# A change to a kernel

A Trainium2 kernel in raw Bass. Each change is traced through the code before it is run; then its result is given, and at the end why.

## The reference

~~~python
import numpy as np
import jax
import jax.numpy as jnp
def _softmax(x, axis=-1):
    return jax.nn.softmax(x, axis=axis)
def _gelu(x):
    return jax.nn.gelu(x, approximate=True)
def _silu(x):
    return jax.nn.silu(x)
def _sigmoid(x):
    return jax.nn.sigmoid(x)
def _layernorm(x, axis=-1, eps=1e-05):
    m = jnp.mean(x, axis=axis, keepdims=True)
    v = jnp.var(x, axis=axis, keepdims=True)
    return (x - m) / jnp.sqrt(v + eps)
def _scatter_add(tgt, idx, src, axis=0):
    return tgt.at[idx].add(src)
def _segment_sum(src, seg, n):
    return jax.ops.segment_sum(src, seg, n)
kernel_name = 'mk_adj_preln_d1_adj_r2_a017d9'
def setup_inputs(seed: int=0):
    np.random.seed(seed)
    _w = jnp.asarray
    def _rec_inputs():
        import jax
        import jax.numpy as jnp
        _gk = jax.random.key(seed)
        x = -0.0002928 + 1 * jax.random.normal(jax.random.fold_in(_gk, 1), (8192, 256), jnp.float32)
        _w = (1.0 + jnp.arange(8192, dtype=jnp.float32)) ** (-0.5)
        _w = _w / _w.mean()
        _pij = jnp.clip(0.000244141 * _w[:, None] * _w[None, :], 0.0, 1.0)
        _a = jax.random.uniform(jax.random.fold_in(_gk, 2), (8192, 8192)) < _pij
        _a = jnp.logical_or(_a, jnp.eye(8192, dtype=bool))
        _af = _a.astype(jnp.float32)
        _af = _af * jax.random.uniform(jax.random.fold_in(_gk, 3), (8192, 8192), jnp.float32, 0.05, 1)
        adj = _af
        return (x, adj)
    x, adj = _rec_inputs()
    def _L0_gnn_setup():
        import jax, jax.numpy as jnp
        import numpy as np
        EPS = 1e-08
        key = jax.random.key(seed)
        k1, k2, k3, k4 = jax.random.split(key, 4)
        N, IN, OUT = (4096, 256, 256)
        x = jax.random.normal(k1, (N, IN), dtype=jnp.float32)
        adj = jax.random.uniform(k2, (N, N), dtype=jnp.float32)
        W = jax.random.normal(k3, (OUT, IN), dtype=jnp.float32) * (1.0 / np.sqrt(IN))
        b = jax.random.normal(k4, (OUT,), dtype=jnp.float32) * 0.01
        return {'x': x, 'adj': adj, 'W': W, 'b': b}
    _L0_gnn_all = _L0_gnn_setup()
    _L0_gnn_in = {k: v for k, v in _L0_gnn_all.items() if k in ('W', 'b')}
    del _L0_gnn_all
    return {'x': x, 'adj': adj, 'L0_gnn_W': _L0_gnn_in['W'], 'L0_gnn_b': _L0_gnn_in['b']}
def reference(x, adj, L0_gnn_W, L0_gnn_b):
    import jax
    import jax.numpy as jnp
    def _L0_gnn_ref(x, adj, W, b):
        import jax, jax.numpy as jnp
        import numpy as np
        EPS = 1e-08
        deg = adj.sum(axis=1)
        dis = (deg + EPS) ** (-0.5)
        a_norm = dis[:, None] * adj * dis[None, :]
        h = a_norm @ x
        return h @ W.T + b
    h = jnp.maximum(_layernorm(x, axis=-1), 0.0)
    x = x + _L0_gnn_ref(h, adj, L0_gnn_W, L0_gnn_b)
    return x
_drawn_inputs = setup_inputs
def setup_inputs(seed=0):
    import zlib
    import numpy as np
    out = dict(_drawn_inputs(seed))
    spreads = {}
    factors = {'L0_gnn_b': 7.393}
    for name, (base, spread) in spreads.items():
        noise = np.random.default_rng([zlib.crc32(name.encode()), seed]).standard_normal(out[name].shape)
        drawn = base * np.exp(spread * noise) if base else spread * noise
        out[name] = jnp.asarray(drawn.astype(out[name].dtype))
    for name, factor in factors.items():
        out[name] = (out[name] * factor).astype(out[name].dtype)
    return out
~~~

## The kernel

This version passes the check below.

~~~python
from contextlib import ExitStack
import concourse.bass as bass
from concourse import mybir
F32 = mybir.dt.float32
F32R = mybir.dt.float32r
ALU = mybir.AluOpType
ACT = mybir.ActivationFunctionType
AX_X = mybir.AxisListType.X
LN_EPS = 1e-5
DEG_EPS = 1e-8
def gnn_block_kernel(nc, x, adj, W, b, out, part_dram):
    N, FD = x.shape
    T = 128
    B = 32
    Q = T // B
    S = 4
    V = 2
    UC = 1024
    RUN = UC // Q
    M = UC // T
    NC = N // UC
    HC = 2
    G = S * HC
    NQ = N // (S * T)
    QP = NQ // NC
    FH = FD // T
    ONES = 2
    E = 3
    L_UNITS = QP * NC * (NC - 1) // 2 + QP * E
    UNITS = QP * NC * NC
    L_TURNS = NQ
    E_TURN = QP * (E - 1)
    assert QP == 2 and FH == 2 and NC == 8 and M == HC * 4 and NC // 2 == E + 1
    FIRST_M = NC
    D_UNITS = NC + QP * NC * (NC - 1) // 2
    def counted(eng, name, start):
        reg = eng.alloc_register(name)
        eng.reg_mov(reg, start)
        return reg
    adj_rows = adj.rearrange("(r p) c -> p r c", p=T)
    adj_blocks = adj.rearrange("(r i) (c a l) -> a i r c l", i=B, a=Q, l=RUN)
    x_rows = x.rearrange("(r p) f -> p r f", p=T)
    x_cols = x.rearrange("(c a m j) f -> c a j m f", a=Q, m=M, j=B)
    out_rows = out.rearrange("(r p) f -> p r f", p=T)
    with ExitStack() as ctx:
        def sb(name, shape, dt=F32):
            return ctx.enter_context(nc.sbuf_tensor(name, shape, dt))
        def pb(name, shape):
            return ctx.enter_context(nc.psum_tensor(name, shape, F32))
        def sem(name):
            return ctx.enter_context(nc.semaphore(name))
        hs = sb("hs", [T, NC * M, 2 * FD + ONES], F32R)
        mt = sb("mt", [T, S, UC])
        dt_ = sb("dt_", [T, S, UC])
        tt = sb("tt", [T, 2, UC])
        hi = sb("hi", [T, 4, 4 * T], F32R)
        lo = sb("lo", [T, 4, 4 * T], F32R)
        dsum = sb("dsum", [T, QP, S * NC])
        deg = sb("deg", [T, QP, S])
        z = sb("z", [T, Q, QP * S])
        nx = sb("nx", [T, M, FD])
        part = sb("part", [T, S, FD + ONES])
        b_bc = sb("b_bc", [T, FD])
        w_sb = sb("w_sb", [T, FH, FD])
        wT = sb("wT", [T, FH, FD])
        totT = sb("totT", [T, FH, T])
        ident = sb("ident", [T, T])
        same = sb("same", [T, T])
        zeros = sb("zeros", [T, T], F32R)
        stats = sb("stats", [T, M, 6])
        mv = sb("mv", [T, M, 2])
        vare = sb("vare", [T, M])
        rstd = sb("rstd", [T, M])
        dege = sb("dege", [T, QP * S])
        disq = sb("disq", [T, QP * S])
        mhalf = sb("mhalf", [T, QP * S])
        disx = sb("disx", [T, M])
        dis = sb("dis", [T, NQ * S])
        tot = dt_[:, 0, :].rearrange("p (s f) -> p s f", s=S)
        xb = [dt_[:, v, :].rearrange("p (s f) -> p s f", s=S) for v in (1, 3)]
        res = dt_[:, 2, :].rearrange("p (s f) -> p s f", s=S)
        acc = [pb(f"acc{s}", [T, 512]) for s in range(S)]
        fin_t = pb("fin_t", [T, 512])
        fin_o = pb("fin_o", [T, 512])
        dis_ps = pb("dis_ps", [T, 512])
        m_loaded = [sem(f"m_loaded{v}") for v in range(S // V)]
        p0_loaded = [sem(f"p0_loaded{s}") for s in range(S)]
        d_loaded = [sem(f"d_loaded{s}") for s in range(S)]
        tt_ready = sem("tt_ready")
        hi_ready = sem("hi_ready")
        lo_ready = sem("lo_ready")
        pieces_used = sem("pieces_used")
        p0_summed = sem("p0_summed")
        d_summed = sem("d_summed")
        quad_summed = sem("quad_summed")
        deg_ready = sem("deg_ready")
        dsum_clear = sem("dsum_clear")
        z_ready = sem("z_ready")
        spread_ready = sem("spread_ready")
        dege_ready = sem("dege_ready")
        disq_ready = sem("disq_ready")
        disx_ready = sem("disx_ready")
        dis_ready = sem("dis_ready")
        nx_loaded = sem("nx_loaded")
        stats_done = sem("stats_done")
        mv_done = sem("mv_done")
        vare_ready = sem("vare_ready")
        rstd_ready = sem("rstd_ready")
        nx_scaled = sem("nx_scaled")
        nx_ready = sem("nx_ready")
        hs_hi = sem("hs_hi")
        hs_ready = sem("hs_ready")
        acc_read = sem("acc_read")
        part_stored = sem("part_stored")
        tot_loaded = sem("tot_loaded")
        tot_used = sem("tot_used")
        totT_ready = sem("totT_ready")
        fin_ready = sem("fin_ready")
        xb_loaded = sem("xb_loaded")
        xb_ready = sem("xb_ready")
        res_ready = sem("res_ready")
        o_ready = sem("o_ready")
        o_stored = sem("o_stored")
        w_loaded = sem("w_loaded")
        b_loaded = sem("b_loaded")
        wT_psum = sem("wT_psum")
        wT_ready = sem("wT_ready")
        ident_ready = sem("ident_ready")
        same_ready = sem("same_ready")
        fills_ready = sem("fills_ready")
        SAME_STEPS = 2 * Q
        FILLS = 5
        block = ctx.enter_context(nc.Block())
        @block.sync
        def _(sp):
            def load_p0(R, c, t, s):
                if t > 0:
                    sp.wait_ge(p0_summed, (t - 1) * S + s + 1)
                sp.dma_start(mt[:, s, :], adj_rows[:, R * S + s, c * UC:(c + 1) * UC]).then_inc(p0_loaded[s], 16)
            def load_m(R, c, u1, v):
                src = [adj_blocks[a, :, bass.ds((R * S + v * V) * Q, V * Q), bass.ds(c, 1), :] for a in range(Q)]
                for a in range(Q):
                    sp.compute_val(src[a].offset * 4)
                if u1 is None:
                    sp.wait_ge(p0_summed, (FIRST_M - 1) * S + (v + 1) * V)
                else:
                    turned = sp.compute_val(u1 * S + (v + 1) * V)
                    sp.wait_ge(tt_ready, turned)
                for a in range(Q):
                    sp.dma_start(mt[a * B:(a + 1) * B, v * V:(v + 1) * V, :].rearrange("i s (b l) -> i (s b) l", b=Q),
                                 src[a].rearrange("i r c l -> i (r c) l")).then_inc(m_loaded[v], 16)
            def load_d(R, c, d1, s):
                src = adj_rows[:, bass.ds(R * S + s, 1), bass.ds(c * UC, UC)]
                sp.compute_val(src.offset * 4)
                if d1 is not None:
                    sp.wait_ge(d_summed, d1 * S + (s + 1))
                sp.dma_start(dt_[:, s:s + 1, :], src).then_inc(d_loaded[s], 16)
            def both(R, i, u1, d1, Rm=None, c=None):
                for v in range(S // V):
                    load_m(R if Rm is None else Rm, i if c is None else c, u1, v)
                    for s in range(v * V, (v + 1) * V):
                        load_d(R, NC - 1 - i, d1, s)
            u_reg = counted(sp, "sp_u", 0)
            d_reg = counted(sp, "sp_d", NC - 1)
            def loop_both(R, first, end):
                with sp.Fori(first, end) as i:
                    both(R, i, sp.snap(u_reg), sp.snap(d_reg))
                    sp.reg_add(u_reg, u_reg, 1)
                    sp.reg_add(d_reg, d_reg, 1)
            def loop_only_d(R, first, end):
                with sp.Fori(first, end) as i:
                    for s in range(S):
                        load_d(R, NC - 1 - i, sp.snap(d_reg), s)
                    sp.reg_add(d_reg, d_reg, 1)
            def loop_only_m(R, first, end):
                with sp.Fori(first, end) as c:
                    for v in range(S // V):
                        load_m(R, c, sp.snap(u_reg), v)
                    sp.reg_add(u_reg, u_reg, 1)
            for R in range(QP):
                for i in range(NC // 2):
                    t = R * (NC // 2) + i
                    for s in range(S):
                        load_d(R, NC - 1 - i, t - 1 if t > 0 else None, s)
                        load_p0(R, i, t, s)
            both(QP, 0, None, NC - 1)
            sp.reg_add(d_reg, d_reg, 1)
            loop_only_d(QP, 1, NC - 1)
            loop_both(QP + 1, 0, 1)
            loop_only_d(QP + 1, 1, NC - 1)
            with sp.Fori(0, QP) as h:
                loop_both(QP * 2 + h, 0, 2)
                loop_only_d(QP * 2 + h, 2, NC - 2)
            with sp.Fori(0, QP) as h:
                loop_both(E * QP + h, 0, E)
                with sp.Fori(0, NC - 2 * E) as c:
                    both(E * QP + h, c + E, sp.snap(u_reg), sp.snap(d_reg), Rm=h, c=c)
                    sp.reg_add(u_reg, u_reg, 1)
                    sp.reg_add(d_reg, d_reg, 1)
                loop_only_m(h, NC - 2 * E, E)
            with sp.Fori(0, QP) as h:
                loop_both(NC // 2 * QP + h, 0, NC // 2)
            with sp.Fori(NC // 2 + 1, NC) as P:
                with sp.Fori(0, QP) as h:
                    loop_both(P * QP + h, 0, NC - P)
                    loop_only_m(P * QP + h, NC - P, P)
            for v in range(S // V):
                load_m(0, E, L_UNITS - 1, v)
            sp.reg_mov(u_reg, L_UNITS)
            loop_only_m(0, E + 1, NC)
            loop_only_m(1, E, NC)
            with sp.Fori(1, NC) as P:
                with sp.Fori(0, QP) as h:
                    loop_only_m(P * QP + h, P, NC)
        @block.tensor
        def _(pe):
            def products(u, c, k, sums):
                s, half = k // HC, k % HC
                end = 2 * FD + (ONES if sums else 0)
                pe.wait_ge(lo_ready, u * G + (k + 1))
                for j in range(4):
                    tile = bass.ds(c * M + (half * 4 + j), 1)
                    for piece, cols in ((hi, (0, FD)), (hi, (FD, end)), (lo, (FD, end))):
                        last = pe.matmul(acc[s][:, 0:cols[1] - cols[0]], piece[:, k % 4, j * T:(j + 1) * T],
                                         hs[:, tile, cols[0]:cols[1]], start=False, stop=True, skip_group_check=True)
                last.then_inc(pieces_used, 1)
            def clear(turn, s):
                if not (isinstance(turn, int) and turn == 0):
                    pe.wait_ge(acc_read, (turn - 1) * S + (s + 1))
                pe.matmul(acc[s][:, 0:2], zeros[:, :], zeros[:, 0:2], start=True, stop=True, skip_group_check=True)
            def spread(P):
                pe.wait_ge(z_ready, (P + 1) * Q)
                pe.matmul(dis_ps[:, 0:QP * S * Q], same[:, :], z[:, :, :], start=True, stop=True
                          ).then_inc(spread_ready, 1)
            def turn_total(n, s):
                pe.wait_ge(acc_read, (n + L_TURNS) * S + (s + 1))
                for f in range(FH):
                    last = pe.transpose(fin_t[:, f * T:(f + 1) * T], tot[:, s, f * T:(f + 1) * T], ident[:, :])
                last.then_inc(tot_used, 1)
            def times_w(n, s):
                pe.wait_ge(totT_ready, n * S + (s + 1))
                for f in range(FH):
                    last = pe.matmul(fin_o[:, 0:FD], totT[:, f, :], wT[:, f, :], start=(f == 0), stop=(f == FH - 1))
                last.then_inc(fin_ready, 1)
            def unit(u, c, turn=None, finish=None, spreads=None, new_h=False, sums=False):
                if new_h:
                    pe.wait_ge(hs_ready, (c + 1) * M)
                for k in range(G):
                    if turn is not None and k % HC == 0:
                        clear(turn, k // HC)
                    products(u, c, k, sums)
                    if spreads is not None and k == 2:
                        spread(spreads)
                    if finish is not None:
                        if 2 <= k <= 5:
                            times_w(finish, k - 2)
                        if 1 <= k <= 4:
                            turn_total(finish, k - 1)
            pe.wait_ge(ident_ready, 2)
            pe.wait_ge(same_ready, SAME_STEPS)
            pe.wait_ge(fills_ready, FILLS)
            pe.wait_ge(w_loaded, 16)
            for f in range(FH):
                for o in range(FH):
                    last = pe.transpose(fin_t[:, (f * FH + o) * T:(f * FH + o + 1) * T],
                                        w_sb[:, o, f * T:(f + 1) * T], ident[:, :])
            last.then_inc(wT_psum, 1)
            pe.wait_ge(wT_ready, 1)
            spread(0)
            for h in range(QP):
                unit(h, 0, turn=h, new_h=True, sums=True)
            u_reg = counted(pe, "pe_u", QP)
            def next_unit(c, **kw):
                unit(pe.snap(u_reg), c, **kw)
                pe.reg_add(u_reg, u_reg, 1)
            def loop_units(first, end, **kw):
                with pe.Fori(first, end) as c:
                    next_unit(c, **kw)
            for h in range(QP):
                next_unit(0, turn=QP + h, spreads=1 if h == 0 else None, sums=True)
                next_unit(1, new_h=True, sums=True)
            for h in range(QP):
                next_unit(0, turn=E_TURN + 2 * h, spreads=E - 1 if h == 0 else None, sums=True)
                loop_units(1, E, new_h=True, sums=True)
                next_unit(0, turn=E_TURN + 2 * h + 1, sums=True)
                loop_units(1, E, sums=True)
            with pe.Fori(E + 1, NC) as P:
                for h in range(QP):
                    next_unit(0, turn=P * QP + h, spreads=P - 1 if h == 0 else None, sums=True)
                    loop_units(1, P, new_h=True, sums=True)
            unit(L_UNITS, E, turn=L_TURNS, spreads=NC - 1)
            pe.reg_mov(u_reg, L_UNITS + 1)
            loop_units(E + 1, NC, new_h=True)
            next_unit(E, turn=L_TURNS + 1, finish=0)
            loop_units(E + 1, NC)
            with pe.Fori(1, NC - 1) as P:
                for h in range(QP):
                    next_unit(P, turn=P * QP + (h + L_TURNS), finish=P * QP + (h - 1))
                    loop_units(P + 1, NC)
            for h in range(QP):
                R = NQ - QP + h
                unit(UNITS - QP + h, NC - 1, turn=L_TURNS + R, finish=R - 1)
            for s in range(S):
                turn_total(NQ - 1, s)
                times_w(NQ - 1, s)
        @block.scalar
        def _(act):
            def upper(u, k):
                g = u * G + k
                s, half = k // HC, k % HC
                if half == 0:
                    act.wait_ge(tt_ready, u * S + (s + 1))
                if not (isinstance(u, int) and u == 0 and k < 4):
                    act.wait_ge(pieces_used, g - 3)
                nc.scalar.activation(hi[:, k % 4, :], tt[:, s % 2, half * 4 * T:(half + 1) * 4 * T], ACT.Copy
                                     ).then_inc(hi_ready, 1)
            def sum_d(h, i, d, s):
                act.wait_ge(d_loaded[s], (d + 1) * 16)
                at = bass.ds(s * NC + (NC - 1) - i, 1)
                nc.scalar.activation(dt_[:, s, :], dt_[:, s, :], ACT.Copy, accum_out=dsum[:, h, at]
                                     ).then_inc(d_summed, 1)
            def relu(P):
                act.wait_ge(nx_scaled, (P + 1) * M)
                nc.scalar.activation(nx[:, :, :], nx[:, :, :], ACT.Relu).then_inc(nx_ready, 1)
            def hs_upper(P, m):
                if m == 0:
                    act.wait_ge(disx_ready, (P + 1) * Q)
                    act.wait_ge(nx_ready, P + 1)
                nc.scalar.activation(hs[:, bass.ds(P * M + m, 1), FD:2 * FD], nx[:, m:m + 1, :], ACT.Copy,
                                     scale=disx[:, m:m + 1]).then_inc(hs_hi, 1)
            def copy_total(n, s):
                act.wait_ge(tot_used, n * S + (s + 1))
                nc.scalar.activation(totT[:, :, :], fin_t[:, 0:FD], ACT.Copy).then_inc(totT_ready, 1)
            def scale_rows(n, s):
                act.wait_ge(fin_ready, n * S + (s + 1))
                if s == 0 and not (isinstance(n, int) and n == 0):
                    act.wait_ge(o_ready, n)
                nc.scalar.activation(res[:, s, :], fin_o[:, 0:FD], ACT.Copy, scale=dis[:, bass.ds(n * S + s, 1)]
                                     ).then_inc(res_ready, 1)
            def spill(turn, u, s, taken):
                if s == 0 and not (isinstance(turn, int) and turn == 0):
                    act.wait_ge(part_stored, turn * 16)
                    act.wait_ge(deg_ready, taken)
                act.wait_ge(pieces_used, u * G + HC * (s + 1))
                nc.scalar.activation(part[:, s, :], acc[s][:, 0:FD + ONES], ACT.Copy).then_inc(acc_read, 1)
            READ_AT = [0, 0, 2, 4]
            HS_AFTER = {6: (0, 1, 2), 7: range(3, M)}
            def unit(u, h=None, i=None, d=None, spills=None, taken=None, finish=None, builds=None,
                     norms=None):
                for k in range(G):
                    if spills is not None:
                        for s in range(S):
                            if READ_AT[s] == k:
                                spill(spills, u - 1, s, spills if taken is None else taken)
                    upper(u, k)
                    if builds is not None:
                        for m in HS_AFTER.get(k, ()):
                            hs_upper(builds, m)
                    if finish is not None and 3 <= k <= 6:
                        if k > 3:
                            scale_rows(finish, k - 4)
                        copy_total(finish, k - 3)
                    if finish is not None and k == 7:
                        scale_rows(finish, S - 1)
                    if k % HC == HC - 1:
                        s = k // HC
                        if d is not None:
                            sum_d(h, i, d, s)
                if norms is not None:
                    relu(norms)
            u_reg = counted(act, "act_u", QP)
            d_reg = counted(act, "act_d", NC)
            def next_both(h, i, u=None, **kw):
                unit(act.snap(u_reg) if u is None else u, h=h, i=i, d=act.snap(d_reg), **kw)
                if u is None:
                    act.reg_add(u_reg, u_reg, 1)
                act.reg_add(d_reg, d_reg, 1)
            def loop_both(h, first, end):
                with act.Fori(first, end) as i:
                    next_both(h, i)
            def loop_only_d(h, first, end):
                with act.Fori(first, end) as i:
                    for s in range(S):
                        sum_d(h, i, act.snap(d_reg), s)
                    act.reg_add(d_reg, d_reg, 1)
            def loop_only_m(first, end):
                with act.Fori(first, end) as _:
                    unit(act.snap(u_reg))
                    act.reg_add(u_reg, u_reg, 1)
            def sums_free(R):
                act.wait_ge(dsum_clear, R - 1)
            def start_quad(P, h):
                after_e = isinstance(P, int) and P == E + 1 and h == 0
                next_both(h, 0, spills=P * QP + (h - 1), taken=P * QP + (h - 1 - QP) + (1 if after_e else 0),
                          builds=P - 1 if h == 0 else None, norms=P if h == 1 else None)
            act.wait_ge(fills_ready, FILLS)
            for h in range(QP):
                for i in range(NC // 2):
                    for s in range(S):
                        sum_d(h, i, h * (NC // 2) + i, s)
                if h == 0:
                    relu(0)
                    act.wait_ge(wT_psum, 1)
                    nc.scalar.activation(wT[:, :, :], fin_t[:, :], ACT.Copy).then_inc(wT_ready, 1)
            for m in range(M):
                hs_upper(0, m)
            for h in range(QP):
                sums_free(QP + h)
                next_both(h, 0, u=h, spills=0 if h else None, norms=1 if h == 1 else None)
                loop_only_d(h, 1, NC - 1)
            for h in range(QP):
                sums_free(2 * QP + h)
                next_both(h, 0, spills=QP + h - 1, builds=1 if h == 0 else None, norms=2 if h == 1 else None)
                next_both(h, 1)
                loop_only_d(h, 2, NC - 2)
            for h in range(QP):
                sums_free(E * QP + h)
                next_both(h, 0, spills=E_TURN + 2 * h - 1, builds=E - 1 if h == 0 else None,
                          norms=E if h == 1 else None)
                loop_both(h, 1, E)
                next_both(h, E, spills=E_TURN + 2 * h, taken=E_TURN + h)
                next_both(h, E + 1)
                loop_only_m(2, E)
            P = NC // 2
            for h in range(QP):
                sums_free(P * QP + h)
                start_quad(P, h)
                loop_both(h, 1, P)
            with act.Fori(NC // 2 + 1, NC - 1) as P:
                for h in range(QP):
                    sums_free(P * QP + h)
                    start_quad(P, h)
                    loop_both(h, 1, NC - P)
                    loop_only_m(NC - P, P)
            P = NC - 1
            for h in range(QP):
                sums_free(P * QP + h)
                start_quad(P, h)
                loop_only_m(1, P)
            unit(L_UNITS, spills=L_TURNS - 1, taken=L_TURNS - 1 - QP, builds=NC - 1)
            act.reg_mov(u_reg, L_UNITS + 1)
            def next_unit(**kw):
                unit(act.snap(u_reg), **kw)
                act.reg_add(u_reg, u_reg, 1)
            loop_only_m(E + 1, NC)
            next_unit(finish=0)
            loop_only_m(E + 1, NC)
            with act.Fori(1, NC - 1) as P:
                for h in range(QP):
                    next_unit(finish=P * QP + (h - 1))
                    loop_only_m(P + 1, NC)
            for h in range(QP):
                unit(UNITS - QP + h, finish=NQ - QP + h - 1)
            for s in range(S):
                copy_total(NQ - 1, s)
                scale_rows(NQ - 1, s)
        @block.vector
        def _(dve):
            def turn_slot(u, s):
                if s % V == 0:
                    dve.wait_ge(m_loaded[s // V], (u + 1) * (16 * Q))
                nc.vector.transpose(tt[:, s % 2, :].rearrange("p (m b i) -> p b m i", m=M, b=Q),
                                    mt[:, s, :].rearrange("p (b m j) -> p b m j", b=Q, m=M)).then_inc(tt_ready, 1)
            def lower(u, k):
                s, half = k // HC, k % HC
                dve.wait_ge(hi_ready, u * G + (k + 1))
                nc.vector.tensor_tensor(lo[:, k % 4, :], tt[:, s % 2, half * 4 * T:(half + 1) * 4 * T],
                                        hi[:, k % 4, :].bitcast(F32), ALU.subtract).then_inc(lo_ready, 1)
            def add_sums(turn, R, h):
                dve.wait_ge(acc_read, (turn + 1) * S)
                dve.wait_ge(quad_summed, R + 1)
                nc.vector.tensor_tensor(deg[:, h, :], deg[:, h, :], part[:, :, FD], ALU.add).then_inc(deg_ready, 1)
            def full(n, u, s):
                dve.wait_ge(tot_loaded, (n + 1) * 16)
                dve.wait_ge(pieces_used, u * G + HC * (s + 1))
                nc.vector.tensor_tensor(tot[:, s, :], tot[:, s, :], acc[s][:, 0:FD], ALU.add).then_inc(acc_read, 1)
            def quad_sums(P, h, d):
                if not (isinstance(P, int) and P == 0):
                    dve.wait_ge(dege_ready, P)
                dve.wait_ge(d_summed, d * S)
                nc.vector.tensor_reduce(deg[:, h, :], dsum[:, h, :].rearrange("p (s c) -> p s c", c=NC),
                                        AX_X, ALU.add).then_inc(quad_summed, 1)
                dve.wait_ge(quad_summed, P * QP + (h + 1))
                nc.vector.memset(dsum[:, h, :], 0.0).then_inc(dsum_clear, 1)
            def deg_eps(P):
                if isinstance(P, int) and P == 0:
                    dve.wait_ge(quad_summed, QP)
                else:
                    dve.wait_ge(deg_ready, P * QP)
                nc.vector.tensor_scalar(dege[:, :], deg[:, :, :].rearrange("p h s -> p (h s)"), DEG_EPS, None, ALU.add
                                        ).then_inc(dege_ready, 1)
            def fill_z(P):
                if not (isinstance(P, int) and P == 0):
                    dve.wait_ge(spread_ready, P)
                dve.wait_ge(disq_ready, P + 1)
                for b_ in range(Q):
                    p = slice(b_ * B, (b_ + 1) * B)
                    nc.vector.tensor_copy(z[p, b_, :], disq[p, :]).then_inc(z_ready, 1)
                nc.vector.tensor_copy(dis[:, bass.ds(P * (QP * S), QP * S)], disq[:, :]).then_inc(dis_ready, 1)
            def x_stats(P, ms):
                for m in ms:
                    if m == 0:
                        dve.wait_ge(nx_loaded, (P + 1) * (16 * Q))
                    nc.vector.bn_stats(stats[:, m, :], nx[:, m, :]).then_inc(stats_done, 1)
            def x_aggr(P):
                for m in range(M):
                    nc.vector.bn_aggr(mv[:, m, :], stats[:, m, :]).then_inc(mv_done, 1)
            def x_var(P):
                dve.wait_ge(mv_done, (P + 1) * M)
                nc.vector.tensor_scalar(vare[:, :], mv[:, :, 1], LN_EPS, None, ALU.add).then_inc(vare_ready, 1)
            def x_scale(P, ms):
                for m in ms:
                    if m == 0:
                        dve.wait_ge(rstd_ready, P + 1)
                    nc.vector.tensor_scalar(nx[:, m, :], nx[:, m, :], mv[:, m, 0:1], rstd[:, m:m + 1],
                                            ALU.subtract, ALU.mult).then_inc(nx_scaled, 1)
            def place_dis(P):
                dve.wait_ge(spread_ready, P + 1)
                for a in range(Q):
                    p = slice(a * B, (a + 1) * B)
                    nc.vector.tensor_copy(disx[p, :].rearrange("p (r b) -> p r b", b=Q),
                                          dis_ps[p, 0:Q * QP * S].rearrange("p (b r) -> p r b", b=Q)
                                          [:, a * HC:(a + 1) * HC, :]).then_inc(disx_ready, 1)
            def hs_lower(P, ms):
                for m in ms:
                    dve.wait_ge(hs_hi, P * M + (m + 1))
                    tile = bass.ds(P * M + m, 1)
                    nc.vector.scalar_tensor_tensor(out=hs[:, tile, 0:FD], in0=nx[:, m:m + 1, :],
                                                   scalar=disx[:, m:m + 1], in1=hs[:, tile, FD:2 * FD].bitcast(F32),
                                                   op0=ALU.mult, op1=ALU.subtract).then_inc(hs_ready, 1)
            READ_AT = [0, 1, 2, 4]
            HS_AFTER = {6: (0, 1, 2), 7: range(3, M)}
            def unit(u, h=None, spills=None, R=None, finish=None, builds=None, norms=None, ends=False):
                for k in range(G):
                    if k in READ_AT:
                        s = READ_AT.index(k)
                        if finish is not None:
                            full(finish, u - 1, s)
                    if norms is not None and k == 2:
                        dve.wait_ge(stats_done, (norms + 1) * M)
                    if spills is not None and k == 4:
                        add_sums(spills, R, h)
                    if builds is not None:
                        if k == 4:
                            deg_eps(builds)
                        if k == 5:
                            fill_z(builds)
                        if k == 6:
                            place_dis(builds)
                    lower(u, k)
                    if norms is not None and 5 <= k <= 6:
                        x_scale(norms, range((k - 5) * M // 2, (k - 4) * M // 2))
                    if k % HC == 0 and not (ends and k + HC == G):
                        if not (isinstance(u, int) and u == 0 and k == 0):
                            dve.wait_ge(lo_ready, u * G + k)
                        turn_slot(u, k // HC + 1) if k + HC < G else turn_slot(u + 1, 0)
                    if norms is not None:
                        if k < 2:
                            x_stats(norms, range(k * M // 2, (k + 1) * M // 2))
                        if k == 2:
                            x_aggr(norms)
                        if k == 3:
                            x_var(norms)
                    if builds is not None:
                        hs_lower(builds, HS_AFTER.get(k, ()))
            u_reg = counted(dve, "dve_u", QP)
            d_reg = counted(dve, "dve_d", NC + QP * sum(NC - P for P in range(1, NC // 2 + 1)))
            def next_unit(**kw):
                unit(dve.snap(u_reg), **kw)
                dve.reg_add(u_reg, u_reg, 1)
            def loop_units(first, end):
                with dve.Fori(first, end) as _:
                    next_unit()
            dve.wait_ge(fills_ready, FILLS)
            for h in range(QP):
                for i in range(NC // 2):
                    for s in range(S):
                        t = h * (NC // 2) + i
                        dve.wait_ge(p0_loaded[s], (t + 1) * 16)
                        nc.vector.tensor_reduce(dsum[:, h, s * NC + i:s * NC + i + 1], mt[:, s, :], AX_X, ALU.add
                                                ).then_inc(p0_summed, 1)
                if h == 0:
                    x_stats(0, range(M))
                    dve.wait_ge(stats_done, M)
                    x_aggr(0)
                    x_var(0)
                    x_scale(0, range(M))
                dve.wait_ge(p0_summed, (h + 1) * (NC // 2) * S)
                quad_sums(0, h, (h + 1) * (NC // 2))
            deg_eps(0)
            fill_z(0)
            place_dis(0)
            hs_lower(0, range(M))
            turn_slot(0, 0)
            for h in range(QP):
                unit(h, h=0, spills=0 if h else None, R=QP, norms=1 if h else None)
                quad_sums(1, h, NC + (NC - 1) * (h + 1))
            for h in range(QP):
                next_unit(h=1 - h, spills=QP + h - 1, R=2 * QP + h - 1, builds=1 if h == 0 else None,
                          norms=2 if h == 1 else None)
                next_unit()
                quad_sums(2, h, NC + QP * (NC - 1) + (h + 1) * (NC - 2))
            for h in range(QP):
                if h == 0:
                    next_unit(h=1, spills=E_TURN - 1, R=E * QP - 1, builds=E - 1)
                else:
                    next_unit(norms=E)
                loop_units(1, E)
                next_unit()
                loop_units(1, E)
                quad_sums(E, h, NC + QP * (NC - 1 + NC - 2) + (h + 1) * (NC - E))
                add_sums(E_TURN + 2 * h, E * QP + h, h)
            first = NC // 2
            for h in range(QP):
                next_unit(builds=E) if h == 0 else next_unit(h=0, spills=first * QP, R=first * QP, norms=first)
                loop_units(1, first)
                quad_sums(first, h, NC + QP * (NC - 1 + NC - 2 + NC - E) + (h + 1) * (NC - first))
            with dve.Fori(first + 1, NC) as P:
                for h in range(QP):
                    next_unit(h=1 - h, spills=P * QP + (h - 1), R=P * QP + (h - 1), builds=P - 1 if h == 0 else None,
                              norms=P if h == 1 else None)
                    loop_units(1, P)
                    with dve.Fori(P, NC) as i:
                        dve.reg_add(d_reg, d_reg, 1)
                    quad_sums(P, h, dve.snap(d_reg))
            unit(L_UNITS, h=1, spills=L_TURNS - 1, R=NQ - 1, builds=NC - 1)
            dve.reg_mov(u_reg, L_UNITS + 1)
            loop_units(E + 1, NC)
            dve.wait_ge(dis_ready, NC)
            next_unit(finish=0)
            loop_units(E + 1, NC)
            with dve.Fori(1, NC - 1) as P:
                for h in range(QP):
                    next_unit(finish=P * QP + (h - 1))
                    loop_units(P + 1, NC)
            for h in range(QP):
                unit(UNITS - QP + h, finish=NQ - QP + h - 1, ends=(h == QP - 1))
            for s in range(S):
                full(NQ - 1, UNITS - 1, s)
        @block.gpsimd
        def _(pool):
            def load_nx(P):
                if not (isinstance(P, int) and P == 0):
                    pool.wait_ge(hs_ready, P * M)
                for a in range(Q):
                    pool.dma_start(nx[a * B:(a + 1) * B, :, :],
                                   x_cols[bass.ds(P, 1), a].rearrange("c j m f -> (c j) m f")
                                   ).then_inc(nx_loaded, 16)
            def power_var(P):
                pool.wait_ge(vare_ready, P + 1)
                nc.gpsimd.tensor_tensor(rstd[:, :], vare[:, :], mhalf[:, 0:M], ALU.pow).then_inc(rstd_ready, 1)
            def power_deg(P):
                pool.wait_ge(dege_ready, P + 1)
                nc.gpsimd.tensor_tensor(disq[:, :], dege[:, :], mhalf[:, :], ALU.pow).then_inc(disq_ready, 1)
            def store_part(turn, R):
                pool.wait_ge(acc_read, turn * S + S)
                pool.dma_start(part_dram[:, bass.ds(R * S, S), :], part[:, :, 0:FD]).then_inc(part_stored, 16)
            def load_tot(n):
                if not (isinstance(n, int) and n == 0):
                    pool.wait_ge(tot_used, n * S)
                pool.dma_start(tot, part_dram[:, bass.ds(n * S, S), :]).then_inc(tot_loaded, 16)
            def load_xb(n, v):
                if not (isinstance(n, int) and n < 2):
                    pool.wait_ge(o_stored, (n - 1) * 16)
                pool.dma_start(xb[v], x_rows[:, bass.ds(n * S, S), :]).then_inc(xb_loaded, 16)
            def add_bias(n, v):
                pool.wait_ge(xb_loaded, (n + 1) * 16)
                bias = b_bc[:, :].rearrange("p (s f) -> p s f", s=1).to_broadcast([T, S, FD])
                nc.gpsimd.tensor_tensor(xb[v], xb[v], bias, ALU.add).then_inc(xb_ready, 1)
            def output(n, v):
                pool.wait_ge(xb_ready, n + 1)
                pool.wait_ge(res_ready, n * S + S)
                nc.gpsimd.tensor_tensor(xb[v], xb[v], res, ALU.add).then_inc(o_ready, 1)
                pool.wait_ge(o_ready, n + 1)
                if isinstance(n, int):
                    rows = n * S
                else:
                    pool.reg_add(out_reg, out_reg, S)
                    rows = pool.snap(out_reg, min_val=S, max_val=(NQ - 2) * S)
                pool.dma_start(out_rows[:, bass.ds(rows, S), :], xb[v]).then_inc(o_stored, 16)
            load_nx(0)
            pool.dma_start(w_sb[:, :, :], W.rearrange("(q p) f -> p q f", p=T)).then_inc(w_loaded, 16)
            pool.dma_start(b_bc[:, :], b.partition_broadcast(T)).then_inc(b_loaded, 16)
            nc.gpsimd.memset(z[:, :, :], 0.0).then_inc(fills_ready, 1)
            nc.gpsimd.memset(hs[:, :, 2 * FD:2 * FD + ONES].bitcast(F32), 1.0).then_inc(fills_ready, 1)
            nc.gpsimd.memset(dsum[:, :, :], 0.0).then_inc(fills_ready, 1)
            nc.gpsimd.memset(mhalf[:, :], -0.5).then_inc(fills_ready, 1)
            nc.gpsimd.memset(zeros[:, :].bitcast(F32), 0.0).then_inc(fills_ready, 1)
            nc.gpsimd.memset(ident[:, :], 0.0).then_inc(ident_ready, 1)
            nc.gpsimd.memset(same[:, :], 0.0).then_inc(same_ready, 1)
            pool.wait_ge(ident_ready, 1)
            nc.gpsimd.affine_select(out=ident[:, :], in_=ident[:, :], compare_op=ALU.not_equal, fill=1.0, base=0,
                                    pattern=[[-1, T]], channel_multiplier=1).then_inc(ident_ready, 1)
            for n, off in enumerate(range(-(Q - 1), Q)):
                pool.wait_ge(same_ready, n + 1)
                nc.gpsimd.affine_select(out=same[:, :], in_=same[:, :], compare_op=ALU.not_equal, fill=1.0,
                                        base=off * B, pattern=[[-1, T]], channel_multiplier=1
                                        ).then_inc(same_ready, 1)
            pool.wait_ge(fills_ready, FILLS)
            power_var(0)
            power_deg(0)
            load_nx(1)
            power_var(1)
            store_part(0, QP)
            power_deg(1)
            store_part(1, QP + 1)
            load_nx(2)
            power_var(2)
            store_part(2, QP + 2)
            power_deg(E - 1)
            store_part(E_TURN - 1, E * QP - 1)
            load_nx(E)
            store_part(E_TURN, E * QP)
            power_var(E)
            store_part(E_TURN + 1, 0)
            store_part(E_TURN + 2, E * QP + 1)
            power_deg(E)
            store_part(E_TURN + 3, 1)
            load_nx(E + 1)
            power_var(E + 1)
            store_part(E_TURN + 4, (E + 1) * QP)
            with pool.Fori(E + 2, NC) as P:
                power_deg(P - 1)
                store_part(P * QP - 1, P * QP - 1)
                load_nx(P)
                power_var(P)
                store_part(P * QP, P * QP)
            power_deg(NC - 1)
            store_part(NQ - 1, NQ - 1)
            pool.wait_ge(part_stored, 16 * L_TURNS)
            pool.wait_ge(b_loaded, 16)
            pool.wait_ge(d_summed, D_UNITS * S)
            load_tot(0)
            load_xb(0, 0)
            add_bias(0, 0)
            load_tot(1)
            load_xb(1, 1)
            output(0, 0)
            add_bias(1, 1)
            out_reg = counted(pool, "pool_out", 0)
            with pool.Fori(1, NQ // 2) as w:
                for v in range(2):
                    load_tot(w * 2 + v)
                    load_xb(w * 2 + v, v)
                    output(w * 2 + (v - 1), 1 - v)
                    add_bias(w * 2 + v, v)
            output(NQ - 1, 1)
            pool.wait_ge(o_stored, 16 * NQ)
_INS = ["x", "adj", "L0_gnn_W", "L0_gnn_b"]
def kernel(**inputs):
    import numpy as _np
    import concourse.bacc as _bacc
    from concourse import mybir as _mybir
    from concourse.bass_utils import run_bass_kernel_spmd as _run
    nc = _bacc.Bacc("TRN2", target_bir_lowering=False, num_devices=1)
    arrays, args = {}, []
    for name in _INS:
        a = _np.ascontiguousarray(inputs[name])
        arrays[f"in_{name}_dram"] = a
        args.append(nc.dram_tensor(f"in_{name}_dram", a.shape, _mybir.dt.from_np(a.dtype), kind="ExternalInput").ap())
    shape = inputs["x"].shape
    out = nc.dram_tensor("out_0_dram", shape, _mybir.dt.float32, kind="ExternalOutput").ap()
    part = nc.dram_tensor("part_dram", (128, shape[0] // 128, shape[1]), _mybir.dt.float32, kind="Internal").ap()
    gnn_block_kernel(nc, *args, out, part)
    r = _run(nc, [arrays], core_ids=[0])
    return r.results[0]["out_0_dram"]
~~~

## The check

Each version is built for the chip and then run in the instruction-level simulator with its race detector on. The run must end, and the outputs must be finite and agree with the reference within bounds. A version can fail by a data race, a semaphore race, a deadlock, NaN or inf, wrong values, a read of memory that it has not written, or a refusal by the build. The simulator fills memory that was never written with NaN and refuses most reads of bytes that still belong to an earlier tile.

## Change 1, to the kernel above

~~~diff
--- before.py
+++ after.py
@@ -71,6 +71,7 @@
         mv = sb("mv", [T, M, 2])
         vare = sb("vare", [T, M])
         rstd = sb("rstd", [T, M])
+        shift = sb("shift", [T, M])
         dege = sb("dege", [T, QP * S])
         disq = sb("disq", [T, QP * S])
         mhalf = sb("mhalf", [T, QP * S])
@@ -106,7 +107,7 @@
         mv_done = sem("mv_done")
         vare_ready = sem("vare_ready")
         rstd_ready = sem("rstd_ready")
-        nx_scaled = sem("nx_scaled")
+        shift_ready = sem("shift_ready")
         nx_ready = sem("nx_ready")
         hs_hi = sem("hs_hi")
         hs_ready = sem("hs_ready")
@@ -319,9 +320,12 @@
                 at = bass.ds(s * NC + (NC - 1) - i, 1)
                 nc.scalar.activation(dt_[:, s, :], dt_[:, s, :], ACT.Copy, accum_out=dsum[:, h, at]
                                      ).then_inc(d_summed, 1)
-            def relu(P):
-                act.wait_ge(nx_scaled, (P + 1) * M)
-                nc.scalar.activation(nx[:, :, :], nx[:, :, :], ACT.Relu).then_inc(nx_ready, 1)
+            def normalise(P):
+                act.wait_ge(shift_ready, P + 1)
+                for m in range(M):
+                    last = nc.scalar.activation(nx[:, m, :], nx[:, m, :], ACT.Relu, bias=shift[:, m:m + 1],
+                                                scale=rstd[:, m:m + 1])
+                last.then_inc(nx_ready, 1)
             def hs_upper(P, m):
                 if m == 0:
                     act.wait_ge(disx_ready, (P + 1) * Q)
@@ -367,7 +371,7 @@
                         if d is not None:
                             sum_d(h, i, d, s)
                 if norms is not None:
-                    relu(norms)
+                    normalise(norms)
             u_reg = counted(act, "act_u", QP)
             d_reg = counted(act, "act_d", NC)
             def next_both(h, i, u=None, **kw):
@@ -399,7 +403,7 @@
                     for s in range(S):
                         sum_d(h, i, h * (NC // 2) + i, s)
                 if h == 0:
-                    relu(0)
+                    normalise(0)
                     act.wait_ge(wT_psum, 1)
                     nc.scalar.activation(wT[:, :, :], fin_t[:, :], ACT.Copy).then_inc(wT_ready, 1)
             for m in range(M):
@@ -508,12 +512,10 @@
             def x_var(P):
                 dve.wait_ge(mv_done, (P + 1) * M)
                 nc.vector.tensor_scalar(vare[:, :], mv[:, :, 1], LN_EPS, None, ALU.add).then_inc(vare_ready, 1)
-            def x_scale(P, ms):
-                for m in ms:
-                    if m == 0:
-                        dve.wait_ge(rstd_ready, P + 1)
-                    nc.vector.tensor_scalar(nx[:, m, :], nx[:, m, :], mv[:, m, 0:1], rstd[:, m:m + 1],
-                                            ALU.subtract, ALU.mult).then_inc(nx_scaled, 1)
+            def x_shift(P):
+                dve.wait_ge(rstd_ready, P + 1)
+                nc.vector.scalar_tensor_tensor(out=shift[:, :], in0=mv[:, :, 0], scalar=-1.0, in1=rstd[:, :],
+                                               op0=ALU.mult, op1=ALU.mult).then_inc(shift_ready, 1)
             def place_dis(P):
                 dve.wait_ge(spread_ready, P + 1)
                 for a in range(Q):
@@ -536,7 +538,9 @@
                         s = READ_AT.index(k)
                         if finish is not None:
                             full(finish, u - 1, s)
-                    if norms is not None and k == 2:
+                    if norms is not None and k == 7:
+                        x_shift(norms)
+                    if norms is not None and k == 4:
                         dve.wait_ge(stats_done, (norms + 1) * M)
                     if spills is not None and k == 4:
                         add_sums(spills, R, h)
@@ -548,18 +552,16 @@
                         if k == 6:
                             place_dis(builds)
                     lower(u, k)
-                    if norms is not None and 5 <= k <= 6:
-                        x_scale(norms, range((k - 5) * M // 2, (k - 4) * M // 2))
                     if k % HC == 0 and not (ends and k + HC == G):
                         if not (isinstance(u, int) and u == 0 and k == 0):
                             dve.wait_ge(lo_ready, u * G + k)
                         turn_slot(u, k // HC + 1) if k + HC < G else turn_slot(u + 1, 0)
                     if norms is not None:
-                        if k < 2:
-                            x_stats(norms, range(k * M // 2, (k + 1) * M // 2))
-                        if k == 2:
+                        if k < 4:
+                            x_stats(norms, range(k * M // 4, (k + 1) * M // 4))
+                        if k == 4:
                             x_aggr(norms)
-                        if k == 3:
+                        if k == 5:
                             x_var(norms)
                     if builds is not None:
                         hs_lower(builds, HS_AFTER.get(k, ()))
@@ -584,7 +586,7 @@
                     dve.wait_ge(stats_done, M)
                     x_aggr(0)
                     x_var(0)
-                    x_scale(0, range(M))
+                    x_shift(0)
                 dve.wait_ge(p0_summed, (h + 1) * (NC // 2) * S)
                 quad_sums(0, h, (h + 1) * (NC // 2))
             deg_eps(0)
~~~

### Trace

1. The diff in order.
- Adds `shift` [T, M] fp32.
- Replaces semaphore `nx_scaled` by `shift_ready`.
- ACT: `relu` (one in-place op over `nx`) becomes `normalise`: eight Relu ops with `bias=shift`, `scale=rstd`, where only the last increments `nx_ready`. Both callers are renamed.
- DVE: `x_scale` becomes `x_shift`, which writes `shift` from `mv` and `rstd`.
- DVE `unit`: `x_shift` goes at k=7 before `lower`. The `stats_done` wait moves from k=2 to k=4, stats move to k=0..3, aggr to k=4, var to k=5, and the k=5,6 scaling goes.
- The P=0 prologue calls `x_shift(0)`.

2. Is the arithmetic the same? The old form was (x − mean)·rstd, then Relu. The new form is func(scale·in + bias) with scale = rstd and bias = −1·mean·rstd, so Relu(rstd·x − mean·rstd). The values are equal up to fp32 rounding. `mv[:, :, 0]` is [128, 8] with step 2, matching `rstd` and `shift`. Relu sits in every activation table set by the Trainium skill's ScalarE page, so no wrong table is met.

3. Are the operands legal and is there space? Each ACT scale and bias is a [128,1] fp32 pointer. The DVE op has two SBUF inputs, both starting at partition 0, so they share a quadrant. SBUF bytes per partition:
- `hs` 64·514·4 = 131584
- `mt` and `dt_` 32768
- `tt`, `hi`, `lo` 24576, giving 188928
- `dsum`, `deg`, `z`, `nx` 256+32+128+8192, giving 197536
- `part` 4128, giving 201664
- `b_bc`, `w_sb`, `wT`, `totT` 6144, giving 207808
- `ident`, `same`, `zeros` 1536, giving 209344
- `stats`, `mv`, `vare`, `rstd` 320, giving 209664
- `dege`, `disq`, `mhalf`, `disx` 128 and `dis` 256, giving 210048
- `shift` 32, giving 210080.

The usable space is about 212,800 bytes, so about 2,700 bytes remain. The semaphore count is unchanged.

4. Are all statistics there before use? With M=8, `range(k * M // 4, (k + 1) * M // 4)` gives 0-1, 2-3, 4-5, 6-7 for k=0..3. At k=4 DVE waits `stats_done` ≥ (P+1)·8, for P=1 that is 16, and every bn_stats increments. `x_aggr` follows late in k=4, and `x_var` at k=5 waits `mv_done` 16. At P=0, DVE waits `stats_done` 8 and `mv_done` 8. The `mv` that `x_shift` reads is therefore covered by the `mv_done` wait.

5. Who writes `rstd` and `shift` before ACT reads them? Pool's `power_var(P)` writes `rstd` and raises `rstd_ready` to P+1. `x_shift` waits for that, writes `shift` and raises `shift_ready` to P+1. ACT waits `shift_ready, P + 1`. The chain covers `rstd` transitively through DVE. The old bytes of `nx` are covered too: DMA to `nx_loaded`, DVE reads to `stats_done`, then this chain. Thus ACT's in-place write cannot overtake a bn_stats read.

6. Can the next round overwrite `rstd`, `shift` or `mv` too early? For P+1, new stats need `nx_loaded` of P+1, and `load_nx(P+1)` waits `hs_ready, (P+1)*M`. `hs_lower` waits `hs_hi`, whose producers run after ACT's `nx_ready` wait. So the rewrites of `mv` (DVE), `rstd` (Pool, after `vare_ready`) and `shift` (DVE) all come after `normalise(P)`. For P=1→2, `hs_ready` reaches 16 before load 2. The last P=7 has no successor.

7. Only the last of eight activations increments `nx_ready`. Could `hs_upper` or DVE see an unfinished `nx[:, 0, :]`? The Trainium skill's PSUM page makes an engine-attached update fire at that instruction's completion, and ScalarE's queue strict FIFO. An independent use on the same engine agrees: `fin_o` is rewritten by `times_w(s+1)` after `totT_ready` alone, while `scale_rows(s)`, issued before that `copy_total`, reads it. There the completion of a later ACT op stands for an earlier one. ACT itself waits `nx_ready` in `hs_upper(P, 0)`, so the read-after-write on its own queue is held by a semaphore. Each of the eight ops touches its own `nx` slice, so none conflicts with its neighbours.

8. Can the later `x_shift` close a cycle? First trip, norms=1: DVE raises `vare_ready` to 2 at k=5, and Pool, after `load_nx(1)` on `hs_ready` 8, runs `power_var(1)` before `store_part(0, QP)`. DVE at k=7 needs only that. In the same unit `add_sums` at k=4 needs `acc_read` 4 from ACT spills of turn 0, whose gates are `pieces_used`, not Pool.

9. For norms=2 the spill of turn 2 waits `part_stored` 32. Pool has issued stores 0 and 1 before `load_nx(2)` and `power_var(2)`, so it passes. For norms=3 the spill of turn 5 waits 80, and stores 0..4 precede `power_var(E)`. In the loop, P=6: the spill of turn 12 waits 192, and store 11 precedes `load_nx(6)` and `power_var(6)`. For P=7, store 13 precedes `power_var(7)` while the spill is turn 14. No cycle appears.

10. ACT reaches `normalise` only after `upper(u,7)`, and DVE's k=7 shift waits on nothing ACT does after that. ACT then resumes. At P=0, ACT waits after its h=0 sums, while DVE's prologue depends on `p0_loaded`, `nx_loaded` and Pool. SP feeds `dt_` and `mt` for h=1 from `d_summed` and `p0_summed` counts already issued for h=0, so the pause resolves. `spread(0)` needs `wT_ready`, which comes after `normalise(0)`, and nothing in `x_shift(0)` needs PE.

11. Do norms and builds meet in one DVE unit? In the loops over h, builds is set only at h=0 and norms only at h=1, and the unit with the last build has no norms, so `hs_lower` and `x_shift` never share one. No reader of `nx_scaled` remains, and `shift_ready` has one producer engine with one increment per P.

12. Weighing these, the riskiest new access is the read of early `nx` slices after the single `nx_ready` increment. It is closed by `last.then_inc(nx_ready, 1)` on a FIFO engine together with `act.wait_ge(nx_ready, P + 1)`. The next is reuse of `shift` and `rstd`, closed by `pool.wait_ge(hs_ready, P * M)`. The forecast is a pass.

Verdict before the run: it passes the check (chance of passing: 90 in 100).

### Result

The version deadlocked.

~~~text
DeadlockException: Deadlock detected!
simulate(): machine quiescent with 41 timeline(s) still parked — deadlock:
  core 0 I-10421: parked on SemWait { wait: SyncWait { sync_type: semaphore, id: 100, ant_name: Some("m_loaded0"), wait_mode: sem_ge_imm, wait_value: Some(192), wait_reg: None }, receive_overhead_ns: 7 }
  core 0 I-12738: parked on SemWait { wait: SyncWait { sync_type: semaphore, id: 121, ant_name: Some("dege_ready"), wait_mode: sem_ge_imm, wait_value: Some(2), wait_reg: None }, receive_overhead_ns: 35 }
  core 0 I-1748: parked on SemWait { wait: SyncWait { sync_type: semaphore, id: 112, ant_name: Some("lo_ready"), wait_mode: sem_ge_imm, wait_value: Some(16), wait_reg: None }, receive_overhead_ns: 29 }
[cut]
~~~

## Trying a fix

The text is cut, so the cycle is recounted from code. `m_loaded0` ≥ 192 is DVE's `turn_slot(2, 0)`, since (2 + 1)·64 = 192; it runs in unit 1 at k=6. `lo_ready` ≥ 16 is PE's last product of unit 1, and `dege_ready` ≥ 2 is Pool's `power_deg(1)`; both are downstream. SP loads unit 2's blocks only after `loop_only_d(QP + 1, 1, NC - 1)`, whose loads need `d_summed`. ACT makes those sums after `normalise(1)`, which waits `shift_ready` 2. The changed line `if norms is not None and k == 7:` puts `x_shift(1)` behind that `turn_slot`, closing the cycle; the old scaling ended before it. The shift must precede k=6's `turn_slot`. Before `lower(u, 6)` is earliest after `x_var` with work between.

~~~diff
--- before.py
+++ after.py
@@ -539,5 +539,5 @@
                         if finish is not None:
                             full(finish, u - 1, s)
-                    if norms is not None and k == 7:
+                    if norms is not None and k == 6:
                         x_shift(norms)
                     if norms is not None and k == 4:
~~~

At k=6 `x_shift` runs before `turn_slot(u + 1, 0)`, so ACT can leave `normalise(1)`, sum the remaining blocks and let SP load unit 2. The wait for `rstd_ready` follows `x_var` at k=5; the passing version already waited for it at k=5, so Pool adds no new cycle. Counts and space stay put. The remaining risk is a hidden race over the eight activations with one `nx_ready` increment, which in-order completion should cover. Chance of passing: 91 in 100.

The patched version passed the check.

The pass confirms that moving `x_shift` to k=6 opens the cycle and that no second fault trips the check; the patched version was not run on a chip. It cures the fault and keeps the change. "with work between" is false: nothing on DVE separates `x_var` from `x_shift`. After `lower(u, k)` at k=6 would supply some. "those sums after `normalise(1)`" excludes D unit 16's load, whose waits end at 64.

## Why change 1 failed

The rule comes from the code: each engine executes its waits in program order, so a producer inherits every wait in front of it. Before the change `x_scale` ran at k=5 and k=6 ahead of `turn_slot`, so `nx_scaled` was complete and `relu(1)` could go on without unit 2's blocks. A chip would hang too, since these semaphore waits cannot be met.

The trace in hindsight. Steps 8 and 10 went wrong. Step 8 says of the shift "DVE at k=7 needs only that", and step 10 says it "waits on nothing ACT does after that". Step 10 looked only at the direct waits of `x_shift`, step 8 at those and at `add_sums`, and both assumed that DVE otherwise reaches k=7 freely. Step 10 also says that SP feeds h=1 at P=0 from counts already issued for h=0. That holds only for the first block of h=1, since the later blocks wait for sums of h=1, but `x_shift(0)` needs none of them and the pause still resolves. Step 9 ends with "No cycle appears", which holds only for the spill and store chain that it checks, and step 12 built its forecast of a pass on these steps. They skipped `turn_slot(u + 1, 0)` at k=6 of the same unit, and no step followed SP's load order after the first h.

Running u=1 by hand shows where the chain closes. SP issues D units 16 to 21 before unit 2's blocks. The load of D unit 16 passes, but that of D unit 17 needs `d_summed` ≥ 65, the first sum of unit 16, which ACT makes only after `normalise(1)`. The space sum, the arithmetic of the shift and the reuse checks in steps 2, 3 and 6 hold on recount, and the patched version passed with them unchanged.

To carry over. When a producer is moved later in an engine's program, list every wait it now stands behind, and follow each to the engine or queue that meets it, through that one's own program order, to see whether it needs the consumer that waits for this producer. Look with most care at units followed by a stretch where only one of two interleaved streams is loaded.
